# A change to a kernel

A Trainium2 kernel in Tile for eight cores. Each change is traced through the code before it is run; then its result is given, and at the end why.

## The inputs

From the reference program:

~~~python
kernel_name = 'mk_macaron_d1_jaxref_r8_17dc33'
~~~

The reference program's inputs, by name, type and shape, before any split over the cores:

~~~text
L0_attn_x: bfloat16 [8, 512, 128]
L0_attn_W_attn: bfloat16 [384, 128]
L0_attn_W_proj: bfloat16 [128, 128]
L0_attn_lora_attn_A: bfloat16 [128, 64]
L0_attn_lora_attn_B: bfloat16 [64, 384]
L0_attn_lora_proj_A: bfloat16 [128, 64]
L0_attn_lora_proj_B: bfloat16 [64, 128]
L0_attn_bn_gamma: bfloat16 [384]
L0_attn_bn_beta: bfloat16 [384]
L0_ffn_gate_w: bfloat16 [32, 128]
L0_ffn_gate_up_w: bfloat16 [32, 128, 128]
L0_ffn_down_w: bfloat16 [32, 128, 64]
~~~

## The kernel

This version passes the check below.

~~~python
import concourse.bass as bass
import concourse.tile as tile
from concourse import mybir
from concourse.masks import make_identity
F32 = mybir.dt.float32
BF16 = mybir.dt.bfloat16
ALU = mybir.AluOpType
ACT = mybir.ActivationFunctionType
AX = mybir.AxisListType
PSUM = bass.MemoryType.PSUM
EPS = 1e-5
NEG = -1.0e30
P = 128
def input_shard_spec():
    eight = ("core_a", "core_b", "hbm")
    return {"L0_attn_x": (eight, None, None),
            "L0_ffn_gate_up_w": (None, eight, None),
            "L0_ffn_down_w": (None, None, eight)}
def kernel(tc, ins, outs):
    nc = tc.nc
    x_in = ins["L0_attn_x"]
    out = outs[0]
    groups = [list(range(8))]
    from contextlib import ExitStack
    from types import SimpleNamespace
    with ExitStack() as st:
        cst = st.enter_context(tc.sbuf_pool(name="cst", bufs=1))
        wk = st.enter_context(tc.sbuf_pool(name="wk", bufs=1))
        rot = st.enter_context(tc.sbuf_pool(name="rot", bufs=8))
        pg = st.enter_context(tc.tile_pool(name="pg", bufs=2, space=PSUM))
        pu = st.enter_context(tc.tile_pool(name="pu", bufs=3, space=PSUM))
        py = st.enter_context(tc.tile_pool(name="py", bufs=1, space=PSUM))
        pm = st.enter_context(tc.tile_pool(name="pm", bufs=2, space=PSUM))
        x_sb = cst.tile([P, 2, 2, 128], BF16, name="x_sb")
        nc.sync.dma_start(out=x_sb[:].rearrange("p h i c -> p h (i c)"),
                          in_=x_in[0].rearrange("(h p i) c -> p h (i c)", h=2, i=2))
        wgu = cst.tile([P, 2, 2, 128], BF16, name="wgu")
        gu_d = ins["L0_ffn_gate_up_w"]
        for t in range(2):
            nc.sync.dma_start(out=wgu[:, t].rearrange("p b h -> p (b h)"),
                              in_=gu_d[:, t * 8:(t + 1) * 8, :].rearrange("e (k b) h -> e k (b h)", k=4))
        gate_sb = cst.tile([32, 128], BF16, name="gate_sb")
        nc.sync.dma_start(out=gate_sb[:], in_=ins["L0_ffn_gate_w"][:, :])
        dwn = cst.tile([P, 32, 8], BF16, name="dwn")
        with nc.allow_non_contiguous_dma("short rows"):
            nc.sync.dma_start(out=dwn[:], in_=ins["L0_ffn_down_w"].rearrange("e h d -> h e d"))
        wat = cst.tile([P, 3, 128], BF16, name="wat")
        la = cst.tile([P, 64], BF16, name="la")
        lb = cst.tile([64, 384], BF16, name="lb")
        wpr = cst.tile([P, 128], BF16, name="wpr")
        pa = cst.tile([P, 64], BF16, name="pa")
        pb = cst.tile([64, 128], BF16, name="pb")
        gam = cst.tile([P, 3], BF16, name="gam")
        bet = cst.tile([P, 3], BF16, name="bet")
        def load_attn():
            nc.sync.dma_start(out=wat[:], in_=ins["L0_attn_W_attn"].rearrange("(i j) c -> i j c", j=3))
            nc.sync.dma_start(out=la[:], in_=ins["L0_attn_lora_attn_A"][:, :])
            nc.sync.dma_start(out=lb[:], in_=ins["L0_attn_lora_attn_B"][:, :])
            nc.sync.dma_start(out=wpr[:], in_=ins["L0_attn_W_proj"][:, :])
            nc.sync.dma_start(out=pa[:], in_=ins["L0_attn_lora_proj_A"][:, :])
            nc.sync.dma_start(out=pb[:], in_=ins["L0_attn_lora_proj_B"][:, :])
            with nc.allow_non_contiguous_dma("gamma/beta"):
                nc.sync.dma_start(out=gam[:], in_=ins["L0_attn_bn_gamma"].rearrange("(g p) -> p g", p=P))
                nc.sync.dma_start(out=bet[:], in_=ins["L0_attn_bn_beta"].rearrange("(g p) -> p g", p=P))
        nc.scalar.preload_act_table_set("natural_log_exp_and_others")
        ident = cst.tile([P, 128], BF16, name="ident")
        make_identity(nc, ident[:])
        cmat = cst.tile([P, 128], BF16, name="cmat")
        nc.gpsimd.tensor_scalar_add(cmat[:], ident[:], -1.0 / 128)
        epsb = cst.tile([P, 1], F32, name="epsb")
        nc.gpsimd.memset(epsb[:], EPS)
        mhalf = cst.tile([P, 4], F32, name="mhalf")
        nc.gpsimd.memset(mhalf[:], -0.5)
        identf = cst.tile([P, 128], F32, name="identf")
        msk = cst.tile([P, 2, 2, 128], BF16, name="msk")
        def late_consts():
            nc.gpsimd.tensor_copy(identf[:], ident[:])
            nc.gpsimd.memset(msk[:], 0.0)
            for i in range(2):
                for k in range(2):
                    nc.gpsimd.affine_select(out=msk[:, i, k, :], in_=msk[:, i, k, :], pattern=[[-1, 128]],
                                            compare_op=ALU.is_ge, fill=NEG, base=(0 if k <= i else -1),
                                            channel_multiplier=1)
        wT = [cst.tile([P, 8, 2, 128], BF16, name=f"wT{t}") for t in range(2)]
        dT = cst.tile([P, 8, 2, 128], BF16, name="dT")
        myw = [cst.tile([P, 2, 128], BF16, name=f"myw{t}") for t in range(2)]
        myd = cst.tile([P, 2, 128], BF16, name="myd")
        def prep_w(t, copy):
            ps = (pg, pu)[t].tile([P, 2, 128], BF16, tag="gu"[t], name=f"wt{t}")
            for b in range(2):
                nc.tensor.transpose(ps[:, b, :], wgu[:, t, b, :], ident[:])
            copy(myw[t][:], ps[:])
        pd = pg.tile([P, 2, 128], BF16, tag="g")
        def prep_d_pe():
            dwv = dwn[:].rearrange("h e (k b) -> h b (e k)", k=4)
            for b in range(2):
                nc.tensor.transpose(pd[:, b, :], dwv[:, b, :], ident[:])
        def share(cc, sem, dst, src):
            return cc.remote_dma_broadcast_einops(
                dst[:].rearrange("p r b h -> p r (b h)"), src[:].rearrange("p b h -> p (b h)"),
                remote_sem=sem, repeat="R p f -> S p R f")
        def ln_stats(src, n, nm):
            st6 = wk.tile([P, n, 6], F32, name="st6" + nm)
            mv = wk.tile([P, n, 2], F32, name="mv" + nm)
            for i in range(n):
                nc.vector.bn_stats(out=st6[:, i, :], in_=src[i])
            for i in range(n):
                nc.vector.bn_aggr(out=mv[:, i, :], in_=st6[:, i, :])
            return mv
        def ln_rstd(mv, n, nm, on_act):
            rs = wk.tile([P, n], F32, name="rs" + nm)
            nmr = wk.tile([P, n], F32, name="nmr" + nm)
            if on_act:
                lv = wk.tile([P, n], F32, name="lv" + nm)
                nc.scalar.activation(lv[:], mv[:, :, 1], ACT.Ln, bias=epsb[:])
                nc.scalar.activation(rs[:], lv[:], ACT.Exp, scale=-0.5)
            else:
                ve = wk.tile([P, n], F32, name="ve" + nm)
                nc.vector.tensor_scalar_add(ve[:], mv[:, :, 1], EPS)
                nc.gpsimd.tensor_tensor(rs[:], ve[:], mhalf[:, :n], op=ALU.pow)
            if on_act:
                ln_nmr(mv, rs, nmr)
            return rs, nmr
        def ln_nmr(mv, rs, nmr):
            nc.vector.scalar_tensor_tensor(nmr[:], mv[:, :, 0], -1.0, rs[:], op0=ALU.mult, op1=ALU.mult)
        def ln_apply(src, mv, rs, nmr, o, zT, nm, engs=("dve", "act")):
            z = wk.tile([P, 2, 128], BF16, name="z" + nm)
            def norm():
                for i in range(2):
                    k = o + i
                    if engs[i] == "act":
                        nc.scalar.activation(z[:, i, :], src[k], ACT.Identity, bias=nmr[:, k:k + 1],
                                             scale=rs[:, k:k + 1])
                    else:
                        eng = nc.vector if engs[i] == "dve" else nc.gpsimd
                        eng.tensor_scalar(z[:, i, :], src[k], mv[:, k, 0:1], rs[:, k:k + 1],
                                          op0=ALU.subtract, op1=ALU.mult)
            def flip(copy=nc.vector.tensor_copy):
                pz = pm.tile([P, 2, 128], BF16, tag="m")
                for i in range(2):
                    nc.tensor.transpose(pz[:, i, :], z[:, i, :], ident[:])
                copy(zT, pz[:].rearrange("p i t -> p (i t)"))
            return norm, flip
        gateT = cst.tile([P, 32], BF16, name="gateT")
        gateC = cst.tile([P, 2, 32], BF16, name="gateC")
        def router(n, nm, zTs, gT, use_exp, rs=None):
            r = {}
            def logits():
                r["pl"] = pl = pm.tile([P, n, 32], F32, tag="m", name="pl" + nm)
                for i in range(n):
                    for k, g in enumerate(gT):
                        nc.tensor.matmul(pl[:, i, :], zTs[i // 2][:, (i % 2) * 128:(i % 2 + 1) * 128], g,
                                         start=(k == 0), stop=(k == len(gT) - 1))
            def top8():
                pl = r["pl"]
                r["m8"] = m8 = wk.tile([P, n, 8], F32, name="m8" + nm)
                r["rep"] = wk.tile([P, n, 32], F32, name="rep" + nm)
                r["lg"] = lg = wk.tile([P, n, 32], F32, name="lg" + nm)
                r["wbs"] = [None] * (n // 2)
                for i in range(n):
                    nc.vector.max(out=m8[:, i, :], in_=pl[:, i, :])
                if rs is not None:
                    for i in range(n):
                        nc.vector.tensor_scalar(lg[:, i, :], pl[:, i, :], m8[:, i, 0:1], rs[:, i:i + 1],
                                                op0=ALU.subtract, op1=ALU.mult)
                else:
                    nc.vector.tensor_tensor(lg[:], pl[:], m8[:, :, 0:1].to_broadcast([P, n, 32]), op=ALU.subtract)
            def match():
                for i in range(n):
                    nc.vector.match_replace(out=r["rep"][:, i, :], in_to_replace=r["m8"][:, i, :],
                                            in_values=r["pl"][:, i, :], imm_value=NEG)
            def act():
                r["ex"] = ex = wk.tile([P, n, 32], F32, name="ex" + nm)
                if use_exp:
                    r["ins"] = nc.scalar.activation(ex[:], r["lg"][:], ACT.Exp)
                else:
                    r["th"] = th = wk.tile([P, n, 32], F32, name="th" + nm)
                    r["ins"] = nc.scalar.activation(th[:], r["lg"][:], ACT.Tanh, scale=0.5)
            def weights1():
                if not use_exp:
                    th, ex = r["th"], r["ex"]
                    dn = wk.tile([P, n, 32], F32, name="dn" + nm)
                    nc.gpsimd.tensor_scalar(dn[:], th[:], -1.0, 1.0, op0=ALU.mult, op1=ALU.add)
                    nc.vector.reciprocal(dn[:], dn[:])
                    nc.vector.scalar_tensor_tensor(ex[:], th[:], 1.0, dn[:], op0=ALU.add, op1=ALU.mult)
            def mask():
                ex = r["ex"]
                nc.vector.scalar_tensor_tensor(ex[:], r["rep"][:], 0.1 * NEG, ex[:], op0=ALU.is_lt, op1=ALU.mult)
            def total():
                r["sm"] = sm = wk.tile([P, n], F32, name="sm" + nm)
                nc.vector.tensor_reduce(out=sm[:], in_=r["ex"][:], axis=AX.X, op=ALU.add)
            def inverse():
                nc.vector.reciprocal(r["sm"][:], r["sm"][:])
            def expand(hh):
                r["cbx"] = cbx = wk.tile([P, 2, 32, 4], BF16, name=f"cbx{nm}{hh}")
                for i in range(2):
                    nc.vector.tensor_scalar(cbx[:, i], r["ex"][:, 2 * hh + i].unsqueeze(2).to_broadcast([P, 32, 4]),
                                            r["sm"][:, 2 * hh + i:2 * hh + i + 1], None, op0=ALU.mult)
            def spread(hh):
                pw = pm.tile([P, 2, 128], BF16, tag="m", name=f"pw{nm}{hh}")
                for i in range(2):
                    nc.tensor.transpose(pw[:, i, :], r["cbx"][:, i].rearrange("p e k -> p (e k)"), ident[:])
                wbc = wk.tile([P, 256], BF16, name=f"wbc{nm}{hh}")
                nc.vector.tensor_copy(wbc[:], pw[:].rearrange("p i t -> p (i t)"))
                r["wbs"][hh] = wbc
            return SimpleNamespace(r=r, logits=logits, top8=top8, match=match, act=act, weights1=weights1, mask=mask,
                                   total=total, inverse=inverse, expand=expand, spread=spread)
        def ffn_front(jj, zT, act_u):
            g = pg.tile([P, 2, 256], F32, tag="g")
            u = pu.tile([P, 2, 256], F32, tag="u")
            for b in range(2):
                nc.tensor.matmul(g[:, b, :], wT[jj % 2][:, jj // 2, b, :], zT, start=True, stop=True)
            for b in range(2):
                nc.tensor.matmul(u[:, b, :], wT[jj % 2][:, 4 + jj // 2, b, :], zT, start=True, stop=True)
            s = rot.tile([P, 2, 256], BF16, tag="s")
            last = nc.scalar.activation(s[:], g[:], ACT.Silu)
            t = rot.tile([P, 2, 256], BF16, tag="t")
            if act_u:
                ub = rot.tile([P, 2, 256], BF16, tag="ub")
                nc.scalar.copy(ub[:], u[:])
                nc.vector.tensor_tensor(t[:], s[:], ub[:], op=ALU.mult)
            else:
                nc.vector.tensor_tensor(t[:], s[:], u[:], op=ALU.mult)
            return t, last
        def ffn_h(t, wbc, pool_h):
            h = rot.tile([P, 2, 256], BF16, tag="h")
            eng = nc.gpsimd if pool_h else nc.vector
            eng.tensor_tensor(h[:], t[:], wbc[:].unsqueeze(1).to_broadcast([P, 2, 256]), op=ALU.mult)
            return h
        def ffn_y(jj, h, y, first):
            for b in range(2):
                for i in range(2):
                    nc.tensor.matmul(y[:, i, :], h[:, b, i * 128:(i + 1) * 128], dT[:, jj, b, :],
                                     start=(first and jj == 0 and b == 0 and i == 0),
                                     stop=(jj == 7 and b == 1), skip_group_check=True)
        LAG_H = 1
        ORDERED = {mybir.EngineType.PE, mybir.EngineType.DVE, mybir.EngineType.Activation}
        ALL4 = ORDERED | {mybir.EngineType.Pool}
        def ffn_stream(zTs, wbs, y, started, hooks, pool_h, act_u, lag, h_from=(1, 1)):
            ts, hs = [], {}
            last = None
            for n in range(20):
                if n < 16:
                    t, last = ffn_front(n % 8, zTs[n // 8], n in act_u)
                    ts.append(t)
                due = [m for m in range(16) if max(m + LAG_H, h_from[m // 8]) == n]
                for m in due:
                    if m not in pool_h:
                        hs[m] = ffn_h(ts[m], wbs()[m // 8], False)
                for f in hooks.get(n, ()):
                    f()
                for m in due:
                    if m in pool_h:
                        hs[m] = ffn_h(ts[m], wbs()[m // 8], True)
                for m in range(16):
                    if m + lag[m] == n:
                        ffn_y(m % 8, hs[m], y[m // 8], not started and m < 8)
            return last
        x_t = [x_sb[:, 0, 0, :], x_sb[:, 0, 1, :], x_sb[:, 1, 0, :], x_sb[:, 1, 1, :]]
        xT = wk.tile([P, 512], BF16, name="xT")
        zTa = [wk.tile([P, 256], BF16, name=f"zTa{h}") for h in range(2)]
        y1 = py.tile([P, 2, 2, 128], F32, tag="y", name="y1")
        ys = [y1[:, h] for h in range(2)]
        warm = pg.tile([P, 128], F32, tag="g", name="warm")
        def busy(n, w=None, cols=128):
            for _ in range(n):
                if w is None:
                    nc.tensor.matmul(warm[:], ident[:], ident[:], start=True, stop=True)
                else:
                    nc.tensor.matmul(w[:, :cols], ident[:], xT[:, :cols], start=True, stop=True)
        order = tc.manual_schedule(engines=ALL4)
        order.__enter__()
        st6 = wk.tile([P, 4, 6], F32, name="st6a")
        mv = wk.tile([P, 4, 2], F32, name="mva")
        busy(3)
        px = pm.tile([P, 4, 128], BF16, tag="m")
        for i in range(4):
            nc.tensor.transpose(px[:, i, :], x_t[i], ident[:])
        prep_w(0, nc.scalar.copy)
        prep_w(1, nc.scalar.copy)
        nc.scalar.copy(xT[:], px[:].rearrange("p i t -> p (i t)"))
        for i in range(4):
            nc.vector.bn_stats(out=st6[:, i, :], in_=x_t[i])
        ps = pm.tile([P, 32], BF16, tag="m")
        nc.tensor.transpose(ps[:], gate_sb[:], ident[:32, :32])
        nc.vector.tensor_copy(gateT[:], ps[:])
        busy(4)
        pc = pu.tile([P, 32], F32, tag="u")
        nc.tensor.matmul(pc[:], cmat[:], gateT[:], start=True, stop=True)
        for i in range(4):
            nc.vector.bn_aggr(out=mv[:, i, :], in_=st6[:, i, :])
        nc.vector.tensor_copy(gateC[:, 0, :], pc[:])
        nc.vector.tensor_tensor(gateC[:, 1, :], pc[:], gateC[:, 0, :], op=ALU.subtract)
        rs, nmr = ln_rstd(mv, 4, "a", True)
        r1 = router(4, "a", [xT[:, 0:256], xT[:, 256:512]], [gateC[:, 0, :], gateC[:, 1, :]], True, rs)
        an0, af0 = ln_apply(x_t, mv, rs, nmr, 0, zTa[0][:], "a0")
        an1, af1 = ln_apply(x_t, mv, rs, nmr, 2, zTa[1][:], "a1", ("pool", "pool"))
        an0()
        busy(5)
        r1.logits()
        r1.top8()
        busy(6)
        prep_d_pe()
        af0(nc.scalar.copy)
        nc.vector.tensor_scalar_mul(myd[:], pd[:], 0.5)
        r1.match()
        with tc.collective(replica_groups=groups, shared_outs=[wT[0][:], wT[1][:], dT[:]], sems=3) as cc:
            sems = cc.sems
            incs = [share(cc, sems[t], wT[t], myw[t]) for t in range(2)]
            an1()
            incs.append(share(cc, sems[2], dT, myd))
            trigger = cc.last_trigger
            cc.wait_inc(sems[0], incs[0], acquire=[wT[0][:]])
            late_consts()
            cc.wait_inc(sems[1], incs[1], acquire=[wT[1][:]])
            cc.wait_inc(sems[2], incs[2], acquire=[dT[:]])
        with tc.issue_after(trigger.ins):
            load_attn()
        r1.act()
        ld0 = nc.scalar.preload_act_table_set("silu_and_others")
        nc.tensor.matmul(y1[:].rearrange("p h i c -> p (h i c)"), ident[:],
                         x_sb[:].rearrange("p h i c -> p (h i c)"),
                         start=True, stop=False, skip_group_check=True)
        busy(5)
        af1()
        r1.mask()
        r1.total()
        r1.inverse()
        r1.expand(0)
        wmT = cst.tile([P, 128, 3], BF16, name="wmT")
        wcT = cst.tile([P, 128], BF16, name="wcT")
        wmTf = wmT[:].rearrange("p i j -> p (i j)")
        lpT = cst.tile([64, 2, 128], BF16, name="lpT")
        wmpT = cst.tile([P, 128], BF16, name="wmpT")
        def prep_a0():
            ps = pm.tile([64, 2, 128], BF16, tag="m")
            nc.tensor.transpose(ps[:, 0, :], la[:], ident[:])
            nc.tensor.transpose(ps[:, 1, :], pa[:], ident[:])
            nc.scalar.copy(lpT[:], ps[:])
        def prep_a1():
            ps = pm.tile([P, 3, 128], F32, tag="m")
            for j in range(3):
                nc.tensor.matmul(ps[:, j, :], wat[:, j, :], ident[:], start=True, stop=False)
                nc.tensor.matmul(ps[:, j, :], lb[:, j * 128:(j + 1) * 128], lpT[:, 0, :], start=False, stop=True)
            nc.scalar.copy(wmT[:].rearrange("p i j -> p j i"), ps[:])
        def prep_p1():
            ps = pm.tile([P, 128], F32, tag="m")
            nc.tensor.matmul(ps[:], wpr[:], ident[:], start=True, stop=False)
            nc.tensor.matmul(ps[:], pb[:], lpT[:, 1, :], start=False, stop=True)
            nc.scalar.copy(wmpT[:], ps[:])
        def prep_p2():
            ps = pm.tile([P, 128], F32, tag="m")
            nc.tensor.matmul(ps[:], wpr[:], wmpT[:], start=True, stop=True)
            nc.scalar.copy(wcT[:], ps[:])
        gqk = cst.tile([P, 2], F32, name="gqk")
        gbv = cst.tile([P, 2], F32, name="gbv")
        vp = [wk.tile([P, 2, 130], BF16, name=f"vp{h}") for h in range(2)]
        def prep_bn():
            nc.gpsimd.tensor_tensor(gqk[:, 0:1], gam[:, 0:1], gam[:, 1:2], op=ALU.mult)
            nc.gpsimd.tensor_tensor(gqk[:, 1:2], bet[:, 0:1], gam[:, 1:2], op=ALU.mult)
            nc.gpsimd.tensor_scalar_mul(gqk[:], gqk[:], float(128 ** -0.5))
            nc.gpsimd.tensor_copy(gbv[:, 0:1], gam[:, 2:3])
            nc.gpsimd.tensor_copy(gbv[:, 1:2], bet[:, 2:3])
            for h in range(2):
                nc.gpsimd.memset(vp[h][:, :, 128:129], 1.0)
        xq = wk.tile([P, 512], F32, name="xq")
        xkv = wk.tile([P, 2, 512], BF16, name="xkv")
        bst = wk.tile([P, 3, 2, 6], F32, name="bst")
        zTb = [wk.tile([P, 256], BF16, name=f"zTb{h}") for h in range(2)]
        def project(h, c):
            pool, tag = (((pm, "m"), (pu, "u"), (pu, "u")), ((pg, "g"), (pg, "g"), (pm, "m")))[h][c]
            ps = pool.tile([P, 256], F32, tag=tag, name=f"qkv{h}{c}")
            nc.tensor.matmul(ps[:], wmTf[:, c * 128:(c + 1) * 128], zTb[h][:], start=True, stop=True)
            return ps
        def evacuate(h, c, ps):
            if c == 0:
                nc.scalar.copy(xq[:, h * 256:(h + 1) * 256], ps[:])
            else:
                nc.scalar.copy(xkv[:, c - 1, h * 256:(h + 1) * 256], ps[:])
        def count(h, c, ps):
            nc.vector.bn_stats(out=bst[:, c, h, :], in_=ps[:])
        srcs = [[ys[h][:, i, :] for i in range(2)] for h in range(2)]
        ra = {}
        def ln2a_stats():
            ra["mv"] = ln_stats(srcs[0], 2, "b0")
            ra["rs"] = ln_rstd(ra["mv"], 2, "b0", False)
        def ln2a_norm():
            ln_nmr(ra["mv"], *ra["rs"])
            n, ra["flip"] = ln_apply(srcs[0], ra["mv"], *ra["rs"], 0, zTb[0][:], "b0")
            n()
        LAG1 = (5, 5, 5, 5, 5, 4, 3, 3, 5, 5, 4, 4, 4, 5, 4, 3)
        ffn_stream([zTa[0][:], zTa[1][:]], lambda: r1.r["wbs"], ys, True, {
            0: [lambda: r1.spread(0)], 1: [lambda: r1.expand(1)], 2: [lambda: r1.spread(1)],
            4: [prep_a0],
            5: [prep_a1],
            7: [prep_bn],
            16: [lambda: nc.scalar.preload_act_table_set("natural_log_exp_and_others"), ln2a_stats],
        }, (0, 1, 2, 5, 7, 9, 11, 13, 14), (7, 9, 10, 11, 13), LAG1)
        w1 = pg.tile([P, 512], F32, tag="g", name="w1")
        prep_p1()
        busy(1, w1, 512)
        prep_p2()
        mvb = ln_stats(srcs[1], 2, "b1")
        rsb, nmrb = ln_rstd(mvb, 2, "b1", True)
        ln2a_norm()
        nb, fb = ln_apply(srcs[1], mvb, rsb, nmrb, 0, zTb[1][:], "b1")
        nb()
        busy(5, w1, 512)
        ra["flip"](nc.scalar.copy)
        fb()
        pa_ = [project(0, c) for c in range(3)]
        pb_ = [project(1, c) for c in range(2)]
        for c in range(3):
            count(0, c, pa_[c])
            evacuate(0, c, pa_[c])
        pb_.append(project(1, 2))
        for c in range(3):
            count(1, c, pb_[c])
            evacuate(1, c, pb_[c])
        w2 = pu.tile([P, 512], F32, tag="u", name="w2")
        busy(16, w2, 512)
        every = wk.tile([P, 8, 3, 12], F32, name="every")
        with tc.collective(replica_groups=groups, shared_outs=[every[:]], sems=1) as cc:
            (recv,) = cc.sems
            inc = cc.remote_dma_broadcast_einops(
                every[:].rearrange("p r c s -> p r (c s)"), bst[:].rearrange("p c h s -> p (c h s)"),
                remote_sem=recv, repeat="R p f -> S p R f")
            cc.wait_inc(recv, inc, acquire=[every[:]])
        x1 = [wk.tile([P, 2, 128], F32, name=f"x1{h}") for h in range(2)]
        for h in range(2):
            nc.scalar.copy(x1[h][:], ys[h][:])
        gs = wk.tile([P, 3, 2], F32, name="gs")
        for c in range(3):
            nc.vector.bn_aggr(out=gs[:, c, :], in_=every[:, :, c, :])
        mneg = wk.tile([P, 1], F32, name="mneg")
        nc.vector.tensor_scalar_mul(mneg[:], gs[:, 0, 0:1], -1.0)
        var = wk.tile([P, 3], F32, name="var")
        rstd = wk.tile([P, 3], F32, name="rstd")
        nc.scalar.activation(var[:], gs[:, :, 1], ACT.Ln, bias=epsb[:])
        nc.scalar.activation(rstd[:], var[:], ACT.Exp, scale=-0.5)
        qa = wk.tile([P, 1], F32, name="qa")
        nc.vector.scalar_tensor_tensor(qa[:], rstd[:, 0:1], rstd[:, 1:2], gqk[:, 0:1], op0=ALU.mult, op1=ALU.mult)
        qt = wk.tile([P, 1], F32, name="qt")
        nc.vector.tensor_tensor(qt[:], rstd[:, 1:2], gqk[:, 1:2], op=ALU.mult)
        qb = wk.tile([P, 1], F32, name="qb")
        nc.vector.scalar_tensor_tensor(qb[:], mneg[:], qa[:], qt[:], op0=ALU.mult, op1=ALU.add)
        qe = [wk.tile([P, 256], BF16, name=f"qe{h}") for h in range(2)]
        nc.vector.tensor_scalar(qe[0][:], xq[:, 0:256], qa[:], qb[:], op0=ALU.mult, op1=ALU.add)
        nc.scalar.activation(qe[1][:], xq[:, 256:512], ACT.Identity, bias=qb[:], scale=qa[:])
        av = wk.tile([P, 1], F32, name="av")
        nc.gpsimd.tensor_tensor(av[:], rstd[:, 2:3], gbv[:, 0:1], op=ALU.mult)
        wca = wk.tile([P, 128], BF16, name="wca")
        nc.gpsimd.tensor_scalar(wca[:], wcT[:], av[:], None, op0=ALU.mult)
        bv = wk.tile([P, 1], F32, name="bv")
        nc.gpsimd.tensor_scalar(bv[:], gs[:, 2, 0:1], av[:], gbv[:, 1:2], op0=ALU.mult, op1=ALU.subtract)
        bvb = wk.tile([P, 128], BF16, name="bvb")
        nc.gpsimd.tensor_scalar(bvb[:], bv[:].to_broadcast([P, 128]), -1.0, None, op0=ALU.mult)
        x2 = [wk.tile([P, 2, 128], F32, name=f"x2{h}") for h in range(2)]
        at = [{} for _ in range(4)]
        spool = ((pg, "g"), (pg, "g"), (pu, "u"), (pu, "u"))
        def a_scores(k):
            h, i = k // 2, k % 2
            n = 256 * (h + 1)
            pool, tag = spool[k]
            at[k]["ss"] = ss = pool.tile([P, 512], F32, tag=tag, name=f"ss{k}")
            nc.tensor.matmul(ss[:, :n], qe[h][:, i * 128:(i + 1) * 128], xkv[:, 0, :n], start=True, stop=False)
            nc.tensor.matmul(ss[:, n - 256:n], ident[:], msk[:, i].rearrange("p k t -> p (k t)"),
                             start=False, stop=True)
        def a_max(k):
            n = 256 * (k // 2 + 1)
            at[k]["nm"] = nm = wk.tile([P, 1], F32, name=f"nm{k}")
            nc.vector.tensor_reduce(out=nm[:], in_=at[k]["ss"][:, :n], axis=AX.X, op=ALU.max, negate=True)
        def a_exp(k):
            n = 256 * (k // 2 + 1)
            at[k]["p"] = p = wk.tile([P, 512], BF16, name=f"p{k}")
            nc.scalar.activation(p[:, :n], at[k]["ss"][:, :n], ACT.Exp, bias=at[k]["nm"][:])
        def a_flip(k):
            n = 256 * (k // 2 + 1)
            pool, tag = spool[k]
            at[k]["pp"] = pp = pool.tile([P, 512], BF16, tag=tag, name=f"pp{k}")
            for b in range(n // 128):
                nc.tensor.transpose(pp[:, b * 128:(b + 1) * 128], at[k]["p"][:, b * 128:(b + 1) * 128], ident[:])
        def a_copy(k, copy):
            n = 256 * (k // 2 + 1)
            at[k]["pT"] = pT = wk.tile([P, 512], BF16, name=f"pT{k}")
            copy(pT[:, :n], at[k]["pp"][:, :n])
        def a_out(k):
            n = 256 * (k // 2 + 1)
            at[k]["po"] = po = pm.tile([P, 130], F32, tag="m", name=f"po{k}")
            for b in range(n // 128):
                nc.tensor.matmul(po[:, :129], at[k]["pT"][:, b * 128:(b + 1) * 128], vp[b // 2][:, b % 2, :129],
                                 start=(b == 0), stop=(b == n // 128 - 1))
        def a_norm(k):
            po = at[k]["po"]
            ri = wk.tile([P, 1], F32, name=f"ri{k}")
            nc.vector.reciprocal(ri[:], po[:, 128:129])
            nc.vector.scalar_tensor_tensor(x2[k // 2][:, k % 2, :], po[:, 0:128], ri[:], x1[k // 2][:, k % 2, :],
                                           op0=ALU.mult, op1=ALU.add)
        vcopy = nc.vector.tensor_copy
        zTc = [wk.tile([P, 256], BF16, name=f"zTc{h}") for h in range(2)]
        src2 = [[x2[h][:, i, :] for i in range(2)] for h in range(2)]
        w3 = py.tile([P, 512], F32, tag="y", name="w3")
        a_scores(0)
        a_scores(1)
        a_max(0)
        a_max(1)
        pv = pm.tile([P, 4, 128], F32, tag="m")
        for i in range(4):
            nc.tensor.matmul(pv[:, i, :], xkv[:, 1, i * 128:(i + 1) * 128], wca[:], start=True, stop=False)
            nc.tensor.matmul(pv[:, i, :], bvb[:], wcT[:], start=False, stop=True)
        a_exp(0)
        a_scores(2)
        a_max(2)
        a_exp(1)
        busy(2, w3, 256)
        a_flip(0)
        a_copy(0, vcopy)
        nc.scalar.copy(vp[0][:, :, 0:128], pv[:, 0:2, :])
        a_flip(1)
        a_scores(3)
        a_copy(1, vcopy)
        nc.scalar.copy(vp[1][:, :, 0:128], pv[:, 2:4, :])
        a_exp(2)
        a_out(0)
        a_out(1)
        a_norm(0)
        a_norm(1)
        mvc = ln_stats(src2[0], 2, "c0")
        rsc = wk.tile([P, 2], F32, name="rsc0")
        lvc = wk.tile([P, 2], F32, name="lvc0")
        nc.scalar.activation(lvc[:], mvc[:, :, 1], ACT.Ln, bias=epsb[:])
        nc.scalar.activation(rsc[:], lvc[:], ACT.Exp, scale=-0.5)
        a_max(3)
        a_exp(3)
        a_flip(2)
        busy(8, w3, 512)
        nf, ff = ln_apply(src2[0], mvc, rsc, None, 0, zTc[0][:], "c0", ("dve", "dve"))
        nf()
        a_copy(2, vcopy)
        ff()
        a_flip(3)
        c0 = router(2, "c0", [zTc[0][:]], [gateT[:]], True)
        c0.logits()
        a_copy(3, vcopy)
        a_out(2)
        c0.top8()
        c0.match()
        c0.act()
        nc.scalar.preload_act_table_set("silu_and_others")
        a_norm(2)
        c0.mask()
        a_out(3)
        c0.total()
        c0.inverse()
        c0.expand(0)
        a_norm(3)
        rb = {}
        def ln3b_stats():
            rb["mv"] = ln_stats(src2[1], 2, "c1")
            rb["rs"] = ln_rstd(rb["mv"], 2, "c1", False)
        def ln3b_norm():
            n, rb["flip"] = ln_apply(src2[1], rb["mv"], *rb["rs"], 0, zTc[1][:], "c1", ("dve", "dve"))
            n()
        wb2 = [None, None]
        def c0_last():
            c0.spread(0)
            wb2[0] = c0.r["wbs"][0]
        res = [wk.tile([P, 256], BF16, name=f"res{h}") for h in range(2)]
        allr = [wk.tile([P, 8, 256], BF16, name=f"allr{h}") for h in range(2)]
        c1 = router(2, "c1", [zTc[1][:]], [gateT[:]], False)
        def c1_last():
            c1.spread(0)
            wb2[1] = c1.r["wbs"][0]
        y2t = py.tile([P, 2, 2, 128], F32, tag="y", name="y2")
        y2 = [y2t[:, h] for h in range(2)]
        def result(h):
            nc.vector.tensor_tensor(res[h][:], x2[h][:].rearrange("p i c -> p (i c)"),
                                    y2[h][:].rearrange("p i c -> p (i c)"), op=ALU.add)
            return cc.remote_dma_broadcast_einops(allr[h][:], res[h][:], remote_sem=cc.sems[h],
                                                  repeat="R p f -> S p R f")
        def store(h, inc):
            cc.wait_inc(cc.sems[h], inc, acquire=[allr[h][:]])
            nc.sync.dma_start(
                out=out.rearrange("r (h p i) c -> h p r (i c)", h=2, i=2)[h], in_=allr[h][:])
        incs2 = []
        LAG2 = (5, 5, 5, 5, 5, 5, 4, 4, 5, 5, 5, 5, 4, 5, 3, 3)
        with tc.collective(replica_groups=groups, shared_outs=[allr[0][:], allr[1][:]], sems=2) as cc:
          ffn_stream([zTc[0][:], zTc[1][:]], lambda: wb2, y2, False, {
            0: [ln3b_stats],
            1: [c0_last],
            2: [ln3b_norm],
            4: [lambda: rb["flip"](nc.scalar.copy)],
            5: [c1.logits, c1.top8, c1.act, c1.match],
            6: [c1.weights1],
            7: [c1.mask, c1.total, c1.inverse, lambda: c1.expand(0)],
            9: [c1_last],
            12: [lambda: incs2.append(result(0))],
          }, (2, 4, 7, 8, 9, 11, 13), (1, 3, 4, 5, 6, 7, 9, 10, 12, 13, 15), LAG2, (2, 10))
          store(0, incs2[0])
          incs2.append(result(1))
          store(1, incs2[1])
        order.__exit__(None, None, None)
~~~

## The check

Each version is built for the chip and then run in the instruction-level simulator with its race detector on. The run must end, and the outputs must be finite and agree with the reference within bounds. A version can fail by a data race, a semaphore race, a deadlock, NaN or inf, wrong values, a read of memory that it has not written, or a refusal by the build. The simulator fills memory that was never written with NaN and refuses most reads of bytes that still belong to an earlier tile. Tile gives a tile its slot at its first write; tiles of one tag take their slots in the order in which the code first writes them, while other ready work may be reordered; a deadlock over slots is found when the kernel is built.

## Change 1, to the kernel above

~~~diff
--- before.py
+++ after.py
@@ -28,8 +28,8 @@
         wk = st.enter_context(tc.sbuf_pool(name="wk", bufs=1))
         rot = st.enter_context(tc.sbuf_pool(name="rot", bufs=8))
         pg = st.enter_context(tc.tile_pool(name="pg", bufs=2, space=PSUM))
-        pu = st.enter_context(tc.tile_pool(name="pu", bufs=3, space=PSUM))
-        py = st.enter_context(tc.tile_pool(name="py", bufs=1, space=PSUM))
+        pu = st.enter_context(tc.tile_pool(name="pu", bufs=2, space=PSUM))
+        py = st.enter_context(tc.tile_pool(name="py", bufs=2, space=PSUM))
         pm = st.enter_context(tc.tile_pool(name="pm", bufs=2, space=PSUM))
         x_sb = cst.tile([P, 2, 2, 128], BF16, name="x_sb")
         nc.sync.dma_start(out=x_sb[:].rearrange("p h i c -> p h (i c)"),
@@ -213,15 +213,16 @@
             for b in range(2):
                 nc.tensor.matmul(u[:, b, :], wT[jj % 2][:, 4 + jj // 2, b, :], zT, start=True, stop=True)
             s = rot.tile([P, 2, 256], BF16, tag="s")
-            last = nc.scalar.activation(s[:], g[:], ACT.Silu)
-            t = rot.tile([P, 2, 256], BF16, tag="t")
+            nc.scalar.activation(s[:], g[:], ACT.Silu)
             if act_u:
                 ub = rot.tile([P, 2, 256], BF16, tag="ub")
                 nc.scalar.copy(ub[:], u[:])
-                nc.vector.tensor_tensor(t[:], s[:], ub[:], op=ALU.mult)
-            else:
-                nc.vector.tensor_tensor(t[:], s[:], u[:], op=ALU.mult)
-            return t, last
+                u = ub
+            return s, u
+        def ffn_t(s, u):
+            t = rot.tile([P, 2, 256], BF16, tag="t")
+            nc.vector.tensor_tensor(t[:], s[:], u[:], op=ALU.mult)
+            return t
         def ffn_h(t, wbc, pool_h):
             h = rot.tile([P, 2, 256], BF16, tag="h")
             eng = nc.gpsimd if pool_h else nc.vector
@@ -236,13 +237,15 @@
         LAG_H = 1
         ORDERED = {mybir.EngineType.PE, mybir.EngineType.DVE, mybir.EngineType.Activation}
         ALL4 = ORDERED | {mybir.EngineType.Pool}
-        def ffn_stream(zTs, wbs, y, started, hooks, pool_h, act_u, lag, h_from=(1, 1)):
-            ts, hs = [], {}
-            last = None
-            for n in range(20):
-                if n < 16:
-                    t, last = ffn_front(n % 8, zTs[n // 8], n in act_u)
-                    ts.append(t)
+        def ffn_stream(zTs, wbs, y, started, hooks, pool_h, act_u, lag, h_from=(1, 1), mid={}):
+            fs, ts, hs = [], [], {}
+            for n in range(-1, 20):
+                if n < 15:
+                    fs.append(ffn_front((n + 1) % 8, zTs[(n + 1) // 8], n + 1 in act_u))
+                for f in mid.get(n, ()):
+                    f()
+                if 0 <= n < 16:
+                    ts.append(ffn_t(*fs[n]))
                 due = [m for m in range(16) if max(m + LAG_H, h_from[m // 8]) == n]
                 for m in due:
                     if m not in pool_h:
@@ -254,13 +257,11 @@
                         hs[m] = ffn_h(ts[m], wbs()[m // 8], True)
                 for m in range(16):
                     if m + lag[m] == n:
-                        ffn_y(m % 8, hs[m], y[m // 8], not started and m < 8)
-            return last
+                        ffn_y(m % 8, hs[m], y[m // 8], not started)
         x_t = [x_sb[:, 0, 0, :], x_sb[:, 0, 1, :], x_sb[:, 1, 0, :], x_sb[:, 1, 1, :]]
         xT = wk.tile([P, 512], BF16, name="xT")
         zTa = [wk.tile([P, 256], BF16, name=f"zTa{h}") for h in range(2)]
-        y1 = py.tile([P, 2, 2, 128], F32, tag="y", name="y1")
-        ys = [y1[:, h] for h in range(2)]
+        ys = [py.tile([P, 2, 128], F32, tag="y", name=f"y1{h}") for h in range(2)]
         warm = pg.tile([P, 128], F32, tag="g", name="warm")
         def busy(n, w=None, cols=128):
             for _ in range(n):
@@ -318,9 +319,10 @@
             load_attn()
         r1.act()
         ld0 = nc.scalar.preload_act_table_set("silu_and_others")
-        nc.tensor.matmul(y1[:].rearrange("p h i c -> p (h i c)"), ident[:],
-                         x_sb[:].rearrange("p h i c -> p (h i c)"),
-                         start=True, stop=False, skip_group_check=True)
+        for h in range(2):
+            nc.tensor.matmul(ys[h][:].rearrange("p i c -> p (i c)"), ident[:],
+                             x_sb[:, h].rearrange("p i c -> p (i c)"),
+                             start=True, stop=False, skip_group_check=True)
         busy(5)
         af1()
         r1.mask()
@@ -390,22 +392,21 @@
             n()
         LAG1 = (5, 5, 5, 5, 5, 4, 3, 3, 5, 5, 4, 4, 4, 5, 4, 3)
         ffn_stream([zTa[0][:], zTa[1][:]], lambda: r1.r["wbs"], ys, True, {
-            0: [lambda: r1.spread(0)], 1: [lambda: r1.expand(1)], 2: [lambda: r1.spread(1)],
-            4: [prep_a0],
-            5: [prep_a1],
+            0: [lambda: r1.spread(0)], 2: [lambda: r1.expand(1)], 3: [lambda: r1.spread(1)],
             7: [prep_bn],
             16: [lambda: nc.scalar.preload_act_table_set("natural_log_exp_and_others"), ln2a_stats],
         }, (0, 1, 2, 5, 7, 9, 11, 13, 14), (7, 9, 10, 11, 13), LAG1)
         w1 = pg.tile([P, 512], F32, tag="g", name="w1")
+        prep_a0()
+        prep_a1()
         prep_p1()
-        busy(1, w1, 512)
-        prep_p2()
         mvb = ln_stats(srcs[1], 2, "b1")
         rsb, nmrb = ln_rstd(mvb, 2, "b1", True)
         ln2a_norm()
         nb, fb = ln_apply(srcs[1], mvb, rsb, nmrb, 0, zTb[1][:], "b1")
         nb()
-        busy(5, w1, 512)
+        prep_p2()
+        busy(4, w1, 512)
         ra["flip"](nc.scalar.copy)
         fb()
         pa_ = [project(0, c) for c in range(3)]
@@ -571,8 +572,7 @@
         def c1_last():
             c1.spread(0)
             wb2[1] = c1.r["wbs"][0]
-        y2t = py.tile([P, 2, 2, 128], F32, tag="y", name="y2")
-        y2 = [y2t[:, h] for h in range(2)]
+        y2 = [py.tile([P, 2, 128], F32, tag="y", name=f"y2{h}") for h in range(2)]
         def result(h):
             nc.vector.tensor_tensor(res[h][:], x2[h][:].rearrange("p i c -> p (i c)"),
                                     y2[h][:].rearrange("p i c -> p (i c)"), op=ALU.add)
~~~

### Trace

1. The diff, in order.
- Pools: `pu` goes from 3 to 2 slots, `py` from 1 to 2.
- `ffn_front` returns `(s, u)`; the new `ffn_t` does the DVE multiply into tag `t`.
- `ffn_stream` runs n from -1 to 19, issues front n+1, then `mid`, then `ffn_t(n)`; the `start` argument becomes `not started`.
- `y1` becomes two tiles `ys[0]`, `ys[1]` of tag `y`.
- The seed matmul becomes two, 256 columns each.
- Stream 1 hooks: `expand(1)` moves to 2, `spread(1)` to 3; `prep_a0` and `prep_a1` move after the stream; `prep_p2` moves after `nb()`; warm-up on `w1` shrinks to one `busy(4)`.
- `y2` becomes two tiles of tag `y`.

2. PSUM space. Every tile fits one bank: the largest are 512 fp32, 2 KiB. `pg` 2 + `pu` 2 + `py` 2 + `pm` 2 = 8 banks, the count the Trainium skill's PSUM page gives. A `[P, 2, 128]` fp32 tile is 1 KiB padded to a bank. SBUF gains no tile. Space closes.

3. Loop indices. n=-1: front(0), nothing else, since no `due`, hook or lag meets -1. n=0: front(1), then `ffn_t(*fs[0])`. n=7: front(8) takes `zTs[1]`, then `ffn_t(7)`. n=14: front(15), `ffn_t(14)`. n=15: no front, `ffn_t(*fs[15])`; `fs` holds 16 pairs. `n + 1 in act_u` groups as `(n+1) in act_u`. `zTs[1]` is now read at n=7: `af1()` precedes stream 1, and in stream 2 `rb["flip"]` is at hook 4. Both writes come first.

4. Can tag `u` with two slots lock up, now that u is read one trip later? Queues are kept in program order by `manual_schedule(engines=ALL4)`, so the test is whether each slot's last reader is written ahead of the next claimant. u0 is written at n=-1, u1 at n=0, and `ffn_t(0)` reads u0 at n=0. u2 is first written at n=1, after it. In the middle, front(9) at n=8 needs u7: m=7 is in `act_u`, so `nc.scalar.copy(ub[:], u[:])` freed it in its own front; for an m not in `act_u`, `ffn_t(m)` at n=m frees its u. Last: front(15) at n=14 needs u13, read at n=13 or earlier. No later reader is needed.

5. The other users of `u`. Before stream 1: wt1 (copied by ScalarE into `myw[1]`), then `pc`, read by the `gateC` lines; u0 and u1 follow both. After it: qkv01 and qkv02 take the slots of u14 and u15; `w2` needs qkv01, whose `count` and `evacuate` precede `busy(16, w2, 512)`. `ss2` needs qkv02, already evacuated. `ss3` needs `w2`, which has no reader and whose writes precede. `pp2` at `a_flip(2)` needs `ss2`, read last by `a_exp(2)`, which precedes. `pp3` at `a_flip(3)` needs `ss3`; `a_exp(3)` precedes. Stream 2's u0 and u1 need pp2 and pp3; `a_copy(2)` and `a_copy(3)` both precede the stream. The lost third slot strands nobody.

6. Tag `g`: each g is read by Silu inside its own front, so front n+2 finds it free. `w1` is now first written at `busy(4, w1, 512)`, when g14 and g15 are consumed; qkv10 and qkv11 follow, one reusing w1 after its last write. Before the stream, `warm` stays live to `busy(5)` while wt0 and then `pd` pass through the other slot, an order the change does not touch.

7. Tag `y`, two slots. First writes: ys[0], ys[1] at the seeds, then `w3`, y2[0], y2[1]. `w3` at `busy(2, w3, 256)` takes a released bank; the last reads of both ys are `nc.scalar.copy(x1[h][:], ys[h][:])`, printed earlier. y2[0] is first written at n=5 with the other bank or w3's; y2[1] at n=13. `w3` ends at `busy(8, w3, 512)`, before. Three tiles never need to live together.

8. Accumulation bits. Question: does either half of y lose a partial sum, or add onto old data? Stream 1 passes `started=True`, so no ffn matmul has `start`; each bank gets its own `start=True` seed covering columns 0 to 255, setting the bits there, so the rest add onto x. Stream 2: `start` fires at jj=0, b=0, i=0 for both halves. The Trainium skill's PSUM page says the first matmul's flag clears the bits of the whole 2 KiB bank; i=1 then finds clear bits and overwrites. With one bank per half, the start for m=8 cannot clear the first half.
Is m=8 the first into y2[1]? LAG2 gives 8→13, 9→14, 10→15, 11→16, 12→16, 14→17, 13→18, 15→18. Yes, and the m=15 stop is last, because m=13 precedes it inside n=18. First half: 0→5 up to 7→11. Stale bits from w3's 512 columns are cleared by that start.

9. Readers of y. `ln2a_stats` at n=16 reads ys[0]; its last ffn_y is m=7 at 7+3=10. `mvb` reads ys[1] after the stream. `result(0)` at hook 12 follows m=7 at 11. The bank is separate from the half still being written, so PE against DVE does not share a bank; dependencies on the same tile are Tile's. Indexing `ys[h][:, i, :]` on a tile gives the shape the earlier slice gave.

10. Moved preparations. `prep_a0` writes `lpT`, then `prep_a1` reads it and writes `wmT`, then `prep_p1` writes `wmpT`, then `prep_p2` writes `wcT`. `project` reads `wmTf` after all of it; `wca` reads `wcT` later still. Their `la`, `pa`, `wat`, `lb` loads precede. `prep_bn` stays at 7. Tag `m` sees pw0, pw1, four preparation tiles each copied by ScalarE at once, then the flips; each reader precedes the claim two places on.

11. Router weights. `ffn_h(0)` is due at n=1; `spread(0)` at n=0 fills `wbs[0]`. `expand(1)` at 2 writes cbx, `spread(1)` at 3 reads it, and m=8 is due at n=9. Stream 2 with h_from (2, 10): `c0_last` at 1, `c1_last` at 9. Both exist in time.

12. Rot depth and operands. t is written at n=m and read at m+1, or n=2 and n=10 for the first of each half; h lives at most four trips; s and ub about one. All fit 8. `ffn_t` has at most one PSUM input, as the PSUM page asks. ScalarE's preload to the log/exp set at n=16 comes after the last Silu at n=14; the copies after it are in every set per the Trainium skill's ScalarE page.

13. Forecast. No step left a fault. The riskiest new access is the delayed read of u with two slots; `if 0 <= n < 16: ts.append(ffn_t(*fs[n]))` stands one trip ahead of the front that reclaims the bank. The version should pass.

Verdict before the run: it passes the check (chance of passing: 92 in 100).

### Result

The version passed the check.

## Why change 1 passed

A near version read memory that it had not written, or went out of bounds:

~~~text
concourse.bass_interp.WorkerFailure: Worker process crashed during simulation: 1 (exit code 1), 2 (exit code 1), 3 (exit code 1), 4 (exit code 1), 5 (exit code 1), 6 (exit code 1), 7 (exit code 1), 8 (exit code 1)
Worker 1 raised RuntimeError: Attempt to read data for psum tensor y20_895 (id: 77) accessed memory that's potentially conflicting with
- y11_159 (line 264, id: 3)
(The other workers' errors are in this exception's `raised`, and on stderr.)
~~~

From that version to this one:

~~~diff
--- before.py
+++ after.py
@@ -258,5 +258,5 @@
                 for m in range(16):
                     if m + lag[m] == n:
-                        ffn_y(m % 8, hs[m], y[m // 8], started)
+                        ffn_y(m % 8, hs[m], y[m // 8], not started)
         x_t = [x_sb[:, 0, 0, :], x_sb[:, 0, 1, :], x_sb[:, 1, 0, :], x_sb[:, 1, 1, :]]
         xT = wk.tile([P, 512], BF16, name="xT")
~~~

The easiest place to break is the `start` flag of `ffn_y`, now that each half of y has its own bank. The rule, from the Trainium skill's PSUM page: a matmul with the flag clears the written-bits of the whole bank and overwrites; without it, a matmul adds wherever the bit is set.

`not started` fits both streams. Stream 1 passes True, so no ffn matmul sets the flag and all add onto the two seeds. Stream 2 passes False, so m=0 and m=8 each clear their own bank at `b == 0 and i == 0`; i=1 finds clear bits and overwrites.

The near version passed `started`, which inverts both. In stream 2 no matmul had the flag. `y2` half 0 took the bank that `ys[1]` had held, whose bits stream 1's matmuls had left set, so its first accumulating matmul had to read old data. The message names exactly that: a read for `y20` conflicting with `y11`. The matmul is likely m=0's at n=5; the message gives no instruction. In stream 1, by the same rule, the flag at m=0 and m=8 would have wiped the bits of the seeds and lost x; no run shows that, since no value comparison was reached.

The two-slot `u` pool holds because `ffn_t(*fs[n])` precedes the front that reclaims the slot.

On a chip. No chip run of this version is shown, and a pass in the simulator leaves that open.

The trace in hindsight. The forecast was right. Step 8 decided it: it follows `started` through both streams, finds one start per half in stream 2 and none in stream 1, and notes that stale bits in the reused bank are cleared by that start. The near run confirms that this flag matters, through a read of `y11`'s bytes for `y20`. Recounting the lags (m=8 at 13, m=15 at 18, m=7 at 10 and 11) and the eight banks agrees. One detail of step 8 is off: it has the first half's start clear stale bits from `w3`, but the near run's message puts `y20` in the bank that `y11` last held, so `w3` had the other bank; the start clears that bank either way, and the conclusion stands. The pass settles the slot order of steps 4 to 7 for the build. No step rested on left-out lines.

To carry over. When an accumulator is split into one PSUM bank per half, and is not instead set to 0 by a VectorE memset with no `start` on any matmul, check for every stream that each bank gets exactly one clearing `start` before its first sum, either from a seed or from the first matmul, and never both.
